# A change to a kernel

A Trainium2 kernel in Tile. Each change is traced through the code before it is run; then its result is given, and at the end why.

## The inputs

The reference program's inputs, by name, type and shape:

~~~text
x: float32 [4, 512, 512]
fside_BxS2xS2_0: float32 [4, 512, 512]
ctx_1024: float32 [4, 512, 256]
L0_attn_in_proj_weight: float32 [2048, 512]
L0_attn_conv1d_weight: float32 [1024, 1, 4]
L0_attn_x_proj_weight: float32 [160, 1024]
L0_attn_dt_proj_weight: float32 [1024, 128]
L0_attn_dt_proj_bias: float32 [1024]
L0_attn_A_log: float32 [1024, 16]
L0_attn_D: float32 [1024]
L0_attn_out_proj_weight: float32 [512, 1024]
L0_ffn_gate_w: float32 [16, 512]
L0_ffn_w1: float32 [16, 128, 512]
L0_ffn_w2: float32 [16, 512, 128]
L0_ffn_w3: float32 [16, 128, 512]
L0_ffn_ws_gate: float32 [512, 512]
L0_ffn_ws_up: float32 [512, 512]
L0_ffn_ws_down: float32 [512, 512]
L0_ffn_shared_gate_w: float32 [1, 512]
~~~

## The kernel

This version passes the check below. Parts that the changes do not touch are left out, as marked.

~~~python
from contextlib import ExitStack
import concourse.bass as bass
import concourse.tile as tile
from concourse import mybir
from concourse.masks import make_identity
from concourse._compat import with_exitstack
F32 = mybir.dt.float32
BF16 = mybir.dt.bfloat16
U32 = mybir.dt.uint32
AF = mybir.ActivationFunctionType
ALU = mybir.AluOpType
AX = mybir.AxisListType
PSUM = bass.MemoryType.PSUM
DRAM = bass.MemoryType.DRAM
P = 128
B = 4
L = 512
DM = 512
NT = L // P
NK = DM // P
DI = 1024
NC = DI // P
DS = 16
DTR = 128
DC = 4
CH = 32
NJ = P // CH
NQ = DI // CH
NQC = P // CH
NG = DS // NJ
NP = 2
NU = NG * NQC // NP
UNITS = [(g + i, p) for g in range(0, NG, 2) for p in range(NQC // NP) for i in range(2)]
GROUPS = [(0, 2), (2, 1), (3, 1)]
BACK_STEPS, FRONT_STEPS, LATE = 165, 110, 100
NB_U = 17
PE, ACT, POOL, SP = "PE", "Activation", "Pool", "SP"
STOP = 1e30
I2 = 256
E = 16
NE = 20
W2 = NK * 2 * P
EPS_LN = 1e-5
EPS_Q = 1e-6
QMAX = 127.0
MAGIC = 12582912.0
def name_of(x):
    return x.tensor.name if hasattr(x, "tensor") else x.name
class Bank:
    def __init__(self, pool, *names):
        self.names, self.held, self.size = [], {}, 0
        self.add(pool, *names)
    def add(self, pool, *names):
        self.names += [(pool, name) for name in names]
        self.size += len(names)
    def take(self, shape, dtype=F32):
        pool, name = self.names.pop(0)
        t = pool.tile(shape, dtype, name=name, tag=name, bufs=1)
        self.held[name_of(t)] = pool, name
        return t
    def done(self, t):
        self.names.append(self.held.pop(name_of(t)))
    def free(self):
        return len(self.names) > 0
    def staged(self, items, product, *stages, freed=1):
        gap = [nothing] * (self.size - freed)
        return staged(items, product, *gap, *stages, every=1 if gap or self.size == freed else freed)
def nothing(item):
    pass
ENGINES_OF = {}
def staged(items, *stages, every=1):
    items = list(items)
    waits = {}
    def step(j):
        for s in reversed(range(len(stages))):
            i, rest = divmod(j - s, every)
            if rest == 0 and 0 <= i < len(items) and stages[s] is not nothing:
                yield s, i
    for j in range((len(items) - 1) * every + len(stages)):
        for s, i in step(j):
            n = PACE.written_so_far()
            waits[i] = stages[s](items[i])
            ENGINES_OF[stages[s].__qualname__] = PACE.engines_since(n)
        after = list(step(j + 1))
        engines = set().union(*(ENGINES_OF.get(stages[s].__qualname__, {"DVE"}) for s, _ in after))
        yield [waits.get(i) for _, i in after] + list(engines)
class Pace:
    FIXED = {"DVE": 60, "Activation": 220, "Pool": 130, "PE": 30, "SP": 60}
    EACH = {"DVE": 1.1, "Activation": 0.92, "Pool": 2.2}
    HOP = 120
    TABLES = {"Exp": 0, "Tanh": 0, "Silu": 1, "Ln": 2}
    SLACK = {"DVE": 200, "Activation": 1500, "Pool": 300, "PE": 4000, "SP": 1000}
    BEHIND = {"DVE": 0, "Activation": 2000, "Pool": 700, "PE": 5500, "SP": 4000}
    def __init__(self, nc):
        self.nc, self.seen, self.table, self.queue = nc, 0, None, 0
        self.engine = dict.fromkeys(self.FIXED, 0)
        self.written, self.read = {}, {}
    def key(self, ap):
        t = ap.bass_ap.tensor
        return t.name, 0 if t.shape[0] == P else ap.bass_ap.offset // (P * DM)
    def take(self, ins):
# ... lines 102 to 110 left out
        keys, outs_ = [self.key(x) for x in ins_], [self.key(x) for x in outs]
        start = max([self.engine[e]] + [self.written.get(k, 0) for k in keys])
        if e != "SP":
            start = max([start] + [max(self.written.get(k, 0), self.read.get(k, 0)) for k in outs_])
        if "DMA" in kind:
            end = start + (950 if e == "Pool" else self.FIXED[e])
# ... lines 117 to 136 left out
        for k in outs_:
            self.written[k] = done
    def update(self):
        ins = self.nc.cur_bb.bb.instructions
        while self.seen < len(ins):
            self.take(ins[self.seen])
            self.seen += 1
    def ready(self, wait):
        if wait is None or isinstance(wait, str):
            return 0
        if callable(wait):
            return 0 if wait() else float("inf")
        if isinstance(wait, (list, tuple)):
            return max([self.ready(w) for w in wait] + [0])
        return self.written.get((name_of(wait), 0), 0)
    def written_so_far(self):
        return len(self.nc.cur_bb.bb.instructions)
    def engines_since(self, n):
        names = {str(x.engine).rsplit(".", 1)[-1] for x in self.nc.cur_bb.bb.instructions[n:]}
        return {e for e in names if e in self.engine}
    def clear(self, wait, late=0):
        self.update()
        now = self.engine["DVE"] + late
        on = engines_in(wait) or {"DVE"}
        return all(self.engine[e] <= now + self.BEHIND[e] for e in on) and self.ready(wait) <= now + min(
            self.SLACK[e] for e in on
        )
def engines_in(wait):
    if isinstance(wait, str):
        return {wait}
    if isinstance(wait, (list, tuple)):
        return set().union(*map(engines_in, wait))
    return set()
def following(b, c, n):
    return (b, c + n) if c + n < NC else (b + 1, c + n - NC)
class Steps:
    def __init__(self, pace, gen):
        self.pace, self.gen, self.wait, self.over, self.written = pace, gen, None, False, 0
        self.due = None
    def go(self):
        if not self.over:
            self.written += 1
            self.wait = next(self.gen, self)
            self.over = self.wait is self
            if self.over:
                self.wait = None
    def go_if_clear(self, due=0):
        if not self.over and self.pace.clear(self.wait, max(0, due - self.written) * LATE):
            self.go()
class Kernel:
    def __init__(self, ctx, tc, args):
# ... lines 188 to 191 left out
        self.const = const = ctx.enter_context(tc.tile_pool(name="const", bufs=1))
        self.dram = ctx.enter_context(tc.tile_pool(name="dram", bufs=1, space=DRAM))
        self.small = ctx.enter_context(tc.tile_pool(name="small", bufs=4))
        self.us = ctx.enter_context(tc.tile_pool(name="us", bufs=NB_U))
        global PACE
        PACE = self.pace = Pace(nc)
        self.ident = const.tile([P, P], F32, name="ident")
        make_identity(nc, self.ident)
        self.identb = const.tile([P, P], BF16, name="identb")
        nc.vector.tensor_copy(self.identb, self.ident)
        self.half = const.tile([P, 4], F32, name="half")
        nc.gpsimd.memset(self.half, 0.5)
        self.mhalf = const.tile([P, 1], F32, name="mhalf")
        nc.gpsimd.memset(self.mhalf, -0.5)
        self.sel = const.tile([P, CH], F32, name="sel")
# ... lines 207 to 209 left out
        T = B * NT
        self.idf = const.tile([P, T, 2], F32, name="idf")
        self.topw = const.tile([P, T, 2], F32, name="topw")
        self.x1 = self.dram.tile([T, P, DM], F32, name="x1")
        self.x2 = self.dram.tile([T, P, DM], F32, name="x2")
        self.x3 = self.dram.tile([T, P, DM], F32, name="x3")
        self.xn_d = [self.dram.tile([n * L, DM], F32, name=f"xn_d{i}") for i, (_, n) in enumerate(GROUPS)]
        self.gz_d = self.dram.tile([B * NC, P, L], F32, name="gz_d")
        self.rows_d = self.dram.tile([B, 2 * DS, L], F32, name="rows_d")
# ... lines 219 to 223 left out
    def ln_stats(self, x):
        nc, small = self.nc, self.small
        stats = small.tile([P, 6], F32, name="ln_stats")
        mv = small.tile([P, 2], F32, name="ln_mv", bufs=8)
        nc.vector.bn_stats(stats, x)
        nc.vector.bn_aggr(mv, stats)
        nc.vector.tensor_scalar_mul(mv[:, 0:1], mv[:, 0:1], -1.0)
        nc.vector.tensor_scalar_add(mv[:, 1:2], mv[:, 1:2], EPS_LN)
        return mv
    def ln_scale(self, mv):
        nc = self.nc
        scale = self.small.tile([P, 2], F32, name="ln_scale", bufs=8)
        nc.gpsimd.tensor_tensor(scale[:, 1:2], mv[:, 1:2], self.mhalf, ALU.pow)
        nc.gpsimd.tensor_mul(scale[:, 0:1], mv[:, 0:1], scale[:, 1:2])
        return scale
    def ln_scaled(self, out, x, scale):
        self.nc.scalar.activation(out, x, AF.Identity, bias=scale[:, 0:1], scale=scale[:, 1:2])
    def transposes(self, tp, x, n):
        for k in range(n):
            self.nc.tensor.transpose(tp[:, k, :], x[:, k * P : (k + 1) * P], self.ident)
    def swish(self, out, t, x):
        self.nc.vector.scalar_tensor_tensor(out, t, 1.0, x, ALU.add, ALU.mult)
    def layernormed(self, b, sb, bank, xnT):
        nc = self.nc
        xs, ln, tp = {}, {}, {}
        def load(t):
            xs[t] = sb.tile([P, DM], F32, name="xin", bufs=4)
            nc.sync.dma_start(xs[t], self.x[b, t * P : (t + 1) * P, :])
        def stats(t):
            ln[t] = self.ln_stats(xs[t])
            return ln[t]
        def scale(t):
            ln[t] = self.ln_scale(ln[t])
            return ln[t]
        def scaled(t):
            self.ln_scaled(xs[t], xs[t], ln[t])
            return xs[t]
        def turn(t):
            tp[t] = bank.take([P, NK, P])
            self.transposes(tp[t], xs[t], NK)
            return tp[t]
        def turned(t):
            nc.scalar.copy(xnT[:, :, t * P : (t + 1) * P], tp[t])
            bank.done(tp[t])
        for t in range(NT):
            load(t)
        yield xs[0]
        for wait in staged(range(NT), stats, scale, scaled, turn, turned):
            yield wait, lambda: bank.free() or any(name_of(x) in bank.held for x in tp.values())
    def in_proj(self, b, bank, xnT, j):
        nc = self.nc
        win = self.win_sb.pop((b, j))
        pj = bank.take([P, L])
        for k in range(NK):
            nc.tensor.matmul(pj, win[:, k, :], xnT[:, k, :], start=(k == 0), stop=(k == NK - 1))
        return pj
    def load_win(self, b, sb, j):
        self.win_sb[b, j] = win = sb.tile([P, NK, P], F32, name="win", bufs=2 if b else 4)
        self.nc.sync.dma_start(win, self.win[j])
    def x_proj_of(self, st, out, part, c):
        w = self.wx_sb[:, :, :DTR] if part == 0 else self.wx_sb[:, :, DTR:]
        self.nc.tensor.matmul(out, w[:, c, :], st["u"][c], start=(c == 0), stop=(c == NC - 1))
    def x_proj(self, st, out, part):
        for c in range(NC):
            self.x_proj_of(st, out, part, c)
    def front(self, b):
        nc, sb, st = self.nc, self.fsb, self.state[b]
        A = self.bank_a
        xnT = sb.tile([P, NK, L], F32, name="xnT", bufs=1)
        yield from self.layernormed(b, sb, A, xnT)
        self.load_win(b, sb, 0)
        self.load_win(b, sb, NC)
        yield lambda: b - 1 in self.started
        for c in range(NC):
# ... lines 298 to 304 left out
            u = self.us.tile([P, L], F32, name="u")
            st["u"].append(u)
            nc.scalar.activation(u, pj, AF.Copy, scale=cw[:, c, DC - 1 : DC])
            v = [None] + [sb.tile([P, L], F32, name=f"tap{j}", tag="xin", bufs=4) for j in range(1, DC)]
# ... lines 309 to 321 left out
            gz = sb.tile([P, L], F32, name="gz", tag="xin", bufs=4)
# ... lines 323 to 339 left out
        dt = self.sb.tile([P, L], F32, name="dt", bufs=1)
# ... lines 341 to 347 left out
        rows = sb.tile([2 * DS, L], F32, name="rows", bufs=1)
# ... lines 349 to 351 left out
        nc.sync.dma_start(self.rows_d[b], rows)
        self.done.add(("rows", b)); print("FRONT",b,getattr(self,"slot",None), self.fronts.written if b else 0)
    def first_front(self, sb, bank):
        nc, st = self.nc, self.state[0]
# ... lines 356 to 365 left out
        def product(c):
            pj[c] = self.in_proj(0, bank, xnT, c)
            self.load_win(0, sb, c + 4)
        def conv(c):
            cw = self.convw_sb
            u = self.us.tile([P, L], F32, name="u")
            nc.scalar.activation(u, pj[c], AF.Copy, scale=cw[:, c, DC - 1 : DC])
            for j in range(1, DC):
                nc.vector.scalar_tensor_tensor(
                    u[:, j:], pj[c][:, : L - j], cw[:, c, DC - 1 - j : DC - j], u[:, j:], ALU.mult, ALU.add
                )
            bank.done(pj[c])
            st["u"].append(u)
        def silu(c):
            nc.scalar.activation(st["u"][c], st["u"][c], AF.Silu, scale=2.0)
        def sums(c):
            self.x_proj_of(st, pdt, 0, c)
            self.x_proj_of(st, pbc[: 2 * DS], 1, c)
        for _ in staged(range(NC), product, conv, silu, nothing, sums):
            pass
        st["dt"] = self.sb.tile([P, L], F32, name="dt", bufs=1)
        nc.scalar.copy(st["dt"], pdt)
        bank.done(pdt)
        rows = sb.tile([2 * DS, L], F32, name="rows", bufs=1)
# ... lines 390 to 395 left out
    def first_gates(self, sb):
        nc = self.nc
        G = self.bank_g
        pz = {}
        def product(c):
            pz[c] = self.in_proj(0, G, self.xnT0, NC + c)
            return pz[c]
        def gate(c):
            if c + 4 < NC:
                self.load_win(0, sb, NC + c + 4)
            pz[c, "g"] = sb.tile([P, L], F32, name="gz0", bufs=3)
            nc.scalar.activation(pz[c, "g"], pz[c], AF.Tanh, scale=0.5)
            return pz[c, "g"]
        def gated(c):
            self.swish(pz[c, "g"], pz[c, "g"], pz[c])
            G.done(pz[c])
            return pz[c, "g"]
        def store(c):
            nc.sync.dma_start(self.gz_d[c], pz[c, "g"])
            self.done.add(("gate", 0, c))
        yield from G.staged(range(NC), product, gate, gated, store, freed=2)
        self.first.close()
    def scan_bc(self, b, g):
        assert ("rows", b) in self.done
        for s in range(2):
            t = self.sb.tile([P, L], F32, name=f"bc{s}{g}", bufs=1)
            src = self.rows_d[b, s * DS : (s + 1) * DS, :].rearrange("(j g) l -> g j l", j=NJ)[g]
            self.nc.sync.dma_start(t, src.unsqueeze(0).to_broadcast([CH, NJ, L]))
            self.state[b]["bc"][s, g] = t
    def delta(self, b, c):
        nc, sb, st = self.nc, self.sb, self.state[b]
        Z = self.bank_a
# ... lines 428 to 433 left out
        e = sb.tile([P, L], F32, name="sp_e", bufs=1)
        w = sb.tile([P, L], F32, name="sp_w", bufs=1)
        r = sb.tile([P, L], F32, name="sp_r", bufs=1)
        dd = sb.tile([P, 2, L], F32, name="dd", bufs=2)
# ... lines 438 to 460 left out
    def spread(self, b, c, p):
        st = self.state[b]
        rep = self.sb.tile([P, NP, 2, L], F32, name="rep", bufs=3)
        for i in range(NP):
            q = p * NP + i
            self.nc.sync.dma_start(
                rep[:, i], st["dd", c][q * CH : (q + 1) * CH].unsqueeze(1).to_broadcast([CH, NJ, 2, L])
            )
        st["rep"][c, p] = rep
    def unit_inputs(self, b, c, n):
        nc, st = self.nc, self.state[b]
        g, p = UNITS[n]
        rep = st["rep"][c, p]
        da = self.pscan.tile([P, NP, L], F32, name="da", bufs=2)
        for i in range(NP):
            q = c * NQC + p * NP + i
            nc.scalar.activation(da[:, i, :], rep[:, i, 0, :], AF.Exp, scale=self.a_sb[:, q, g : g + 1])
        bu = self.sb.tile([P, NP, L], F32, name="bu", bufs=2)
        nc.gpsimd.tensor_mul(bu, st["bc"][0, g].unsqueeze(1).to_broadcast([P, NP, L]), rep[:, :, 1, :])
        st["da"][c, n], st["bu"][c, n] = da, bu
    def unit_scan(self, b, c, n):
        st = self.state[b]
        daf = st["da"][c, n].rearrange("p j l -> p (j l)")
        buf = st["bu"].pop((c, n)).rearrange("p j l -> p (j l)")
        self.nc.vector.tensor_tensor_scan(daf, daf, buf, 0.0, ALU.mult, ALU.add)
    def unit_out(self, b, c, n):
        st = self.state[b]
        g, p = UNITS[n]
        h = self.sb.tile([P, NP, L], F32, name="h", bufs=5)
        self.nc.vector.tensor_mul(h, st["da"].pop((c, n)), st["bc"][1, g].unsqueeze(1).to_broadcast([P, NP, L]))
        st["h"][c, g, p] = h
    def state_sums(self, b, c, g0):
        nc, st = self.nc, self.state[b]
        if g0 == 0:
            st["py"] = self.pscan.tile([P, L], F32, name="py", bufs=1)
            nc.tensor.matmul(st["py"], self.skips.pop((b, c)), st["u"][c], start=True, stop=False)
        py = st["py"]
# ... lines 498 to 506 left out
    def skip(self, b, c):
        if b < B:
            self.skips[b, c] = t = self.sb.tile([P, P], F32, name="skip", bufs=2)
            self.nc.sync.dma_start(t, self.skipw[c])
    def gate(self, b, c):
        st = self.state[b]
        assert ("gate", b, c) in self.done
        st["gz"] = self.sb.tile([P, L], F32, name="gzl", bufs=1)
        self.nc.sync.dma_start(st["gz"], self.gz_d[b * NC + c])
    def gated(self, b, c):
        st = self.state[b]
        self.nc.vector.scalar_tensor_tensor(st["u"][c], st["py"], 0.5, st["gz"], ALU.mult, ALU.mult)
    def back(self, b, G):
        nc, tc, st = self.nc, self.tc, self.state[b]
        with ExitStack() as outer:
            keep = outer.enter_context(tc.tile_pool(name=f"keep{b}", bufs=1, reuse_waits="tile", side="right"))
            xn = keep.tile([P, NT, DM], F32, name="xn")
            with tc.tile_pool(name=f"out{b}", bufs=2, reuse_waits="tile", side="right") as sb:
                wout = sb.tile([P, NC, DM], F32, name="wout", bufs=1)
# ... lines 526 to 530 left out
                def load(t):
                    xr[t] = sb.tile([P, DM], F32, name="xr", bufs=4)
                    nc.sync.dma_start(xr[t], self.x[b, t * P : (t + 1) * P, :])
                def product(t):
                    po[t] = G.take([P, DM])
                    for c in range(NC):
                        nc.tensor.matmul(
                            po[t], st["u"][c][:, t * P : (t + 1) * P], wout[:, c, :], start=(c == 0), stop=(c == NC - 1)
                        )
                    return po[t]
                def added(t):
                    nc.vector.tensor_add(xr[t], xr[t], po[t])
                    G.done(po[t])
                    ln[t] = self.ln_stats(xr[t])
                    return ln[t]
                def scale(t):
                    nc.sync.dma_start(self.x1[b * NT + t], xr[t])
                    ln[t] = self.ln_scale(ln[t])
                    return ln[t]
                def scaled(t):
                    self.ln_scaled(xn[:, t, :], xr[t], ln[t])
                for t in range(NT):
                    load(t)
                    yield
                yield PE, wout, lambda: ("scan", b) in self.done
                yield from G.staged(range(NT), product, added, scale, scaled)
                self.done.add(("out_proj", b))
            with tc.tile_pool(name=f"quant{b}", bufs=2, reuse_waits="tile", side="right") as sb:
                def load(t):
                    nc.sync.dma_start(xr[:, t, :], self.x1[b * NT + t])
                    return xr
                def add(t):
                    nc.gpsimd.tensor_add(xr[:, t, :], xr[:, t, :], xn[:, t, :])
                    return xr
                def store(t):
                    nc.sync.dma_start(self.x2[b * NT + t], xr[:, t, :])
                yield from self.quant_linear(sb, G, xn, self.fsideT[b], DM)
                yield ACT, xn, self.no_table
                self.table = True
# ... lines 570 to 572 left out
                for t in range(NT):
                    nc.gpsimd.tensor_mul(xn[:, t, :I2], xn[:, t, :I2], xn[:, t, I2:])
                    if t % 2:
                        yield xn, POOL
                yield from self.quant_linear(sb, G, xn, self.ctxwT[b], I2)
                xr = sb.tile([P, NT, DM], F32, name="xr2", tag="w", bufs=1)
                yield from staged(range(NT), load, add, store)
        yield from self.moe_front(b, G)
    def quant_linear(self, sb, G, x, wT, width):
        nc, small = self.nc, self.small
        nk = width // P
        amw = small.tile([P, NK], F32, name="amw")[:, :nk]
        amx = small.tile([P, NK], F32, name="amx")[:, :nk]
        w = sb.tile([P, NK, DM], F32, name="w", bufs=1)[:, :nk, :]
        for k in range(nk):
            nc.sync.dma_start(w[:, k, :], wT[k * P : (k + 1) * P, :])
        xT = sb.tile([P, NK, L], F32, name="xT", bufs=1)[:, :nk, :]
        tp = {}
        def turn(k):
            tp[k] = G.take([P, NT, P])
            for t in range(NT):
                nc.tensor.transpose(tp[k][:, t, :], x[:, t, k * P : (k + 1) * P], self.ident)
            return tp[k]
        def largest(k):
            flat = tp[k].rearrange("p t q -> p (t q)")
            nc.vector.tensor_reduce(amx[:, k : k + 1], flat, AX.X, ALU.max, apply_absolute_value=True)
            nc.scalar.copy(xT[:, k, :], flat)
            G.done(tp[k])
            return w
        def largest_w(k):
            nc.vector.tensor_reduce(amw[:, k : k + 1], w[:, k, :], AX.X, ALU.max, apply_absolute_value=True)
        yield PE, x
        yield from G.staged(range(nk), turn, largest, largest_w)
        s = small.tile([P, NK], F32, name="s")[:, :nk]
        rs = small.tile([P, NK], F32, name="rs")[:, :nk]
# ... lines 608 to 617 left out
        ds = sb.tile([P, NK, P], F32, name="ds", bufs=1)
# ... lines 619 to 621 left out
        wsc = small.tile([P, 4], F32, name="wsc")
        rwsc = small.tile([P, 4], F32, name="rwsc")
        xsc = small.tile([P, NT], F32, name="xsc")
        rxsc = small.tile([P, NT], F32, name="rxsc")
        ps = {}
        def scale(sc, rsc):
            nc.vector.tensor_scalar(sc, sc, EPS_Q, 1.0 / QMAX, ALU.max, ALU.mult)
            nc.vector.reciprocal(rsc, sc)
        def scaled(src, d):
            ps = G.take([P, nk, P])
            for k in range(nk):
                nc.tensor.matmul(ps[:, k, :], src[k], d[:, k, :], start=True, stop=True)
            return ps
        def flat(ps):
            return ps.rearrange("p k q -> p (k q)")
        def w_rows(o):
            ps[o] = scaled([w[:, k, o * P : (o + 1) * P] for k in range(nk)], ds)
            return ps[o]
        def w_largest(o):
            nc.vector.tensor_reduce(wsc[:, o : o + 1], flat(ps[o]), AX.X, ALU.max, apply_absolute_value=True)
            G.done(ps[o])
        yield from G.staged(range(4), w_rows, w_largest)
        scale(wsc, rwsc)
        yield ACT, rwsc
        drs = sb.tile([P, NK, P], F32, name="drs", tag="ds", bufs=1)
        for k in range(nk):
            nc.scalar.activation(drs[:, k, :], self.ident, AF.Copy, scale=rs[:, k : k + 1])
        def row_of(cols):
            pr = G.take([P, 4, P])
            for j in range(4):
                nc.tensor.matmul(
                    pr[:, j, :], cols[:, j : j + 1].to_broadcast([P, P]), self.ident, start=True, stop=True
                )
            return pr
        def kept(pr, name):
            out = sb.tile([P, DM], F32, name=name, bufs=1)
            nc.scalar.copy(out, pr.rearrange("p j q -> p (j q)"))
            G.done(pr)
            return out
# ... lines 661 to 667 left out
        wqT = sb.tile([P, NK, DM], BF16, name="wqT", bufs=1)[:, :nk, :]
        xqT = sb.tile([P, NK, L], BF16, name="xqT", bufs=1)[:, :nk, :]
        xq = {}
        def w_scaled(k):
            nc.vector.scalar_tensor_tensor(
                w[:, k, :], w[:, k, :], s[:, k : k + 1], rwsc_row, ALU.mult, ALU.mult
            )
            return w
        def w_magic(k):
            nc.scalar.activation(w[:, k, :], w[:, k, :], AF.Copy, bias=MAGIC)
        def w_integer(k):
            nc.scalar.activation(wqT[:, k, :], w[:, k, :], AF.Copy, bias=-MAGIC)
        def x_rows(t):
            ps[t] = scaled([xT[:, k, t * P : (t + 1) * P] for k in range(nk)], drs)
            return ps[t]
        def x_largest(t):
            one = slice(t, t + 1)
            nc.vector.tensor_reduce(xsc[:, one], flat(ps[t]), AX.X, ALU.max, apply_absolute_value=True)
            scale(xsc[:, one], rxsc[:, one])
            return rxsc
        def x_magic(t):
            nc.scalar.activation(
                x[:, t, DM - width :], flat(ps[t]), AF.Copy, bias=MAGIC, scale=rxsc[:, t : t + 1]
            )
            G.done(ps[t])
        def x_integer(t):
            xq[t] = sb.tile([P, DM], BF16, name="xq")[:, :width]
            nc.scalar.activation(xq[t], x[:, t, DM - width :], AF.Copy, bias=-MAGIC)
            return xq[t]
        def x_turned(t):
            ps[t] = G.take([P, nk, P], BF16)
            for k in range(nk):
                nc.tensor.transpose(ps[t][:, k, :], xq[t][:, k * P : (k + 1) * P], self.identb)
            return ps[t]
        def x_kept(t):
            nc.scalar.copy(xqT[:, :, t * P : (t + 1) * P], ps[t])
            G.done(ps[t])
        yield from G.staged(range(NT), x_rows, x_largest, x_magic, freed=2)
        rounded = staged(range(nk), w_scaled, w_magic, w_integer)
        for wait in G.staged(range(NT), lambda t: None, x_integer, x_turned, x_kept):
            yield wait, next(rounded, None)
        for wait in rounded:
            yield wait
        def product(t):
            ps[t] = G.take([P, DM])
            for k in range(nk):
                nc.tensor.matmul(
                    ps[t], xqT[:, k, t * P : (t + 1) * P], wqT[:, k, :], start=(k == 0), stop=(k == nk - 1)
                )
            return ps[t]
        def out(t):
            nc.vector.scalar_tensor_tensor(x[:, t, :], ps[t], xsc[:, t : t + 1], wsc_row, ALU.mult, ALU.mult)
            G.done(ps[t])
        yield PE, wqT, xqT
        yield from G.staged(range(NT), product, out)
    def moe_front(self, b, G):
        nc, tc = self.nc, self.tc
        group = max(i for i, (first, _) in enumerate(GROUPS) if first <= b)
        first = GROUPS[group][0]
        with tc.tile_pool(name=f"moe{b}", bufs=2, reuse_waits="tile", side="right") as sb:
            gate = sb.tile([P, NK, E + 1], F32, name="gate", bufs=1)
            nc.sync.dma_start(gate, self.gatew)
            xnT = sb.tile([P, NK, L], F32, name="xnT3", bufs=1)
            w2 = sb.tile([P, NE - E, DM], F32, name="ws2", bufs=1)
            ws, xr, ln, ps = {}, {}, {}, {}
            def load(t):
                xr[t] = sb.tile([P, DM], F32, name="xr3", bufs=4)
                nc.sync.dma_start(xr[t], self.x2[b * NT + t])
            def stats(t):
                ln[t] = self.ln_stats(xr[t])
                return ln[t]
            def scale(t):
                ln[t] = self.ln_scale(ln[t])
                return ln[t]
            def scaled(t):
                self.ln_scaled(xr[t], xr[t], ln[t])
                return xr[t]
            def turn(t):
                r = (b - first) * L + t * P
                nc.sync.dma_start(self.xn_d[group][r : r + P, :], xr[t])
                ps[t] = G.take([P, NK, P])
                self.transposes(ps[t], xr[t], NK)
                return ps[t]
            def turned(t):
                nc.scalar.copy(xnT[:, :, t * P : (t + 1) * P], ps[t])
                G.done(ps[t])
            def weights(e):
                if e < NE - E:
                    ws[e] = sb.tile([P, W2], F32, name="ws13")
                    nc.sync.dma_start(ws[e], self.wexp[(E + e) * P : (E + e + 1) * P, :W2])
            for t in range(NT):
                load(t)
            yield xr[0]
            yield from staged(range(NT), stats, scale, scaled, turn, turned)
            weights(0)
            weights(1)
            for e in range(NE - E):
                nc.sync.dma_start(w2[:, e, :], self.wexp[(E + e) * P : (E + e + 1) * P, W2:])
            sg = yield from self.route(sb, G, b, xnT, gate)
            hs = {}
            def up(e):
                ps[e] = G.take([P, L])
                for k in range(NK):
                    o = (2 * k + 1) * P
                    nc.tensor.matmul(ps[e], ws[e][:, o : o + P], xnT[:, k, :], start=(k == 0), stop=(k == NK - 1))
                weights(e + 2)
                return ps[e]
            def gate_of(e):
                ps[e, "g"] = G.take([P, L])
                for k in range(NK):
                    o = 2 * k * P
                    nc.tensor.matmul(
                        ps[e, "g"], ws[e][:, o : o + P], xnT[:, k, :], start=(k == 0), stop=(k == NK - 1)
                    )
                return ps[e, "g"]
            def silu(e):
                hs[e] = sb.tile([P, L], F32, name="hsh", bufs=4)
                nc.scalar.activation(hs[e], ps[e, "g"], AF.Tanh, scale=0.5)
                return hs[e]
            def swish(e):
                self.swish(hs[e], hs[e], ps[e, "g"])
                G.done(ps[e, "g"])
            def times(e):
                nc.vector.scalar_tensor_tensor(hs[e], hs[e], 0.5, ps[e], ALU.mult, ALU.mult)
                G.done(ps[e])
                return hs[e]
            yield from staged(range(NE - E), gate_of, silu, swish, up, times, every=2)
            def down(t):
                ps[t] = G.take([P, DM])
                for e, h in hs.items():
                    nc.tensor.matmul(
                        ps[t], h[:, t * P : (t + 1) * P], w2[:, e, :], start=(e == 0), stop=(e == NE - E - 1)
                    )
                return ps[t], xr[t]
            def add(t):
                nc.vector.scalar_tensor_tensor(xr[t], ps[t], sg[:, t : t + 1], xr[t], ALU.mult, ALU.add)
                G.done(ps[t])
                return xr[t]
            def store(t):
                nc.sync.dma_start(self.x3[b * NT + t], xr[t])
            for t in range(NT):
                load(t)
            yield PE, list(hs.values())
            yield from G.staged(range(NT), down, add, store)
        self.done.add(("moe", b))
    def route(self, sb, G, b, xnT, gate):
# ... lines 814 to 825 left out
        lg = sb.tile([P, NT, E + 1], F32, name="lg")
        nc.vector.tensor_copy(lg, pl[:, :, : E + 1])
        G.done(pl)
        m = sb.tile([P, NT], F32, name="rt_m")
        nc.vector.tensor_reduce(m, lg[:, :, :E], AX.X, ALU.max, negate=True)
        p = sb.tile([P, NT, E + 1], F32, name="rt_p")
# ... lines 832 to 836 left out
        sg = sb.tile([P, NT], F32, name="sg")
# ... lines 838 to 842 left out
        top = sb.tile([P, NT, 8], F32, name="rt_top")
        idx = sb.tile([P, NT, 8], U32, name="rt_idx")
        for t in range(NT):
            nc.vector.max(top[:, t, :], p[:, t, :E])
            nc.vector.max_index(idx[:, t, :], top[:, t, :], p[:, t, :E])
            if t % 2:
                yield
        nc.vector.tensor_copy(self.idf[:, b * NT : (b + 1) * NT, :], idx[:, :, 0:2])
        nc.vector.tensor_add(m, top[:, :, 0], top[:, :, 1])
        nc.vector.reciprocal(m, m)
        nc.vector.tensor_mul(
            self.topw[:, b * NT : (b + 1) * NT, :], top[:, :, 0:2], m.unsqueeze(2).to_broadcast([P, NT, 2])
        )
        self.done.add(("route", b))
        return sg
    def experts(self, sb, group, bank, ahead):
        nc = self.nc
        first, n = GROUPS[group]
        T, t0 = n * NT, first * NT
        NS = 2 * T + E - 1
        yield lambda: ("route", first + n - 1) in self.done
        pos = sb.tile([P, T, 2], U32, name=f"pos{group}", bufs=1)
        tok = sb.tile([P, NS], U32, name=f"tok{group}", bufs=1)
        wrow = sb.tile([P, NS], U32, name=f"wrow{group}", bufs=1)
        yield from self.sort(sb, bank, t0, T, pos, tok, wrow)
        y_d = self.dram.tile([NS * P, DM], F32, name=f"y_d{group}")
        yield from self.expert_tiles(sb, bank, ahead, NS, tok, wrow, self.xn_d[group], y_d)
        yield lambda: ("moe", first + n - 1) in self.done
        xr, ys = {}, {}
        def load(t):
            xr[t] = sb.tile([P, DM], F32, name="xr4", tag="xs")
            nc.sync.dma_start(xr[t], self.x3[t0 + t])
            ys[t] = sb.tile([P, 2, DM], F32, name="yg", tag="wx")
            for i in range(2):
                nc.gpsimd.indirect_dma_start(
                    out=ys[t][:, i, :],
                    out_offset=None,
                    in_=y_d,
                    in_offset=bass.IndirectOffsetOnAxis(ap=pos[:, t, i : i + 1], axis=0),
                )
            return ys[t], xr[t]
        def add(t):
            for i in range(2):
                nc.vector.scalar_tensor_tensor(
                    xr[t], ys[t][:, i, :], self.topw[:, t0 + t, i : i + 1], xr[t], ALU.mult, ALU.add
                )
            return xr[t]
        def store(t):
            b, r = divmod(t0 + t, NT)
            nc.sync.dma_start(self.out[b, r * P : (r + 1) * P, :], xr[t])
        yield from staged(range(T), load, add, store)
    def sort(self, sb, G, t0, T, pos, tok, wrow):
        nc = self.nc
        NS = 2 * T + E - 1
        def iota(name, pattern, base, mult):
            n = 1
            for _, size in pattern:
                n *= size
            t = sb.tile([P, n], F32, name=name, bufs=1)
            nc.gpsimd.iota(
                t, pattern=pattern, base=base, channel_multiplier=mult, allow_small_or_imprecise_dtypes=True
            )
            return t
        iota_e = iota("iota_e", [[1, E]], 0, 0)
        iota_p = iota("iota_p", [[1, P]], 0, 0)
        iota_s = iota("iota_s", [[1, NS]], 0, 0)
        tokf = iota("tokf", [[P, T]], 0, 1)
        lane = iota("lane", [[0, 1]], 0, 1)
        lower = sb.tile([P, P], F32, name="lower", bufs=1)
        nc.gpsimd.memset(lower, 1.0)
        nc.gpsimd.affine_select(lower, lower, [[1, P]], ALU.is_gt, 0.0, base=0, channel_multiplier=-1)
        ones = sb.tile([P, P], F32, name="ones", bufs=1)
        nc.gpsimd.memset(ones, 1.0)
        keep = sb.tile([P, E, T], F32, name="keep", bufs=1)
        nc.gpsimd.memset(keep, 1.0)
        nc.gpsimd.memset(keep[:, :, 0:1], 0.0)
        mk = [sb.tile([P, T, E], F32, name=f"mk{i}", bufs=1) for i in range(2)]
        for i in range(2):
            nc.vector.tensor_tensor(
                mk[i],
                iota_e.unsqueeze(1).to_broadcast([P, T, E]),
                self.idf[:, t0 : t0 + T, i : i + 1].to_broadcast([P, T, E]),
                ALU.is_equal,
            )
        both = sb.tile([P, T, E], F32, name="both", bufs=1)
        nc.vector.tensor_add(both, mk[0], mk[1])
        yield both, G.free
        flat = both.rearrange("p t e -> p (t e)")
        pr = G.take([P, 2, T, E])
        nc.tensor.matmul(pr[:, 0].rearrange("p t e -> p (t e)"), lower, flat, start=True, stop=True)
        nc.tensor.matmul(pr[:, 1].rearrange("p t e -> p (t e)"), ones, flat, start=True, stop=True)
        yield pr
        early = sb.tile([P, T, E], F32, name="early", bufs=1)
        nc.vector.tensor_copy(early, pr[:, 0])
        tot = sb.tile([P, E, T], F32, name="tot", tag="both", bufs=1)
        nc.vector.tensor_copy(tot, pr[:, 1].rearrange("p t e -> p e t"))
        G.done(pr)
        run = sb.tile([P, E, T], F32, name="run", bufs=1)
        nc.vector.tensor_tensor_scan(
# ... lines 942 to 949 left out
        n = sb.tile([P, E], F32, name="n_tiles", bufs=1)
        nc.vector.tensor_scalar(n, run[:, :, T - 1], (P - 1) / 2.0, 1.0 / P, ALU.add, ALU.mult)
        nc.vector.tensor_scalar(n, n, MAGIC, -MAGIC, ALU.add, ALU.add)
        end = sb.tile([P, E], F32, name="end", bufs=1)
        nc.vector.tensor_tensor_scan(end, ones[:, :E], n, 0.0, ALU.mult, ALU.add)
        first = sb.tile([P, E], F32, name="first", bufs=1)
        nc.vector.tensor_sub(first, end, n)
        nc.vector.tensor_scalar_mul(first, first, float(P))
        past = sb.tile([P, NS, E], F32, name="past", tag="wx")
# ... lines 959 to 964 left out
        ex = sb.tile([P, NS], F32, name="ex", bufs=1)
# ... lines 966 to 973 left out
        posf = sb.tile([P, T, 2], F32, name="posf", bufs=1)
# ... lines 975 to 978 left out
        sl = sb.tile([P, T, 2], F32, name="sl", bufs=1)
        nc.vector.tensor_scalar(sl, posf, -(P - 1) / 2.0, 1.0 / P, ALU.add, ALU.mult)
        nc.vector.tensor_scalar(sl, sl, MAGIC, -MAGIC, ALU.add, ALU.add)
        rm = sb.tile([P, T, 2], F32, name="rm", bufs=1)
# ... lines 983 to 985 left out
        for t in range(T):
            for i in range(2):
                at_r = sb.tile([P, P], F32, name="at_r", bufs=2)
                nc.vector.tensor_scalar(at_r, iota_p, rm[:, t, i : i + 1], None, ALU.is_equal)
                at_s = sb.tile([P, NS], F32, name="at_s", bufs=2)
# ... lines 991 to 999 left out
    def expert_tiles(self, sb, bank, ahead, NS, tok, wrow, xn_d, y_d):
        nc = self.nc
        xs, ws = {}, {}
        few = min(ahead, 3)
        def load(s):
            xs[s] = sb.tile([P, DM], F32, name="xs")
# ... lines 1006 to 1011 left out
            ws[s] = sb.tile([P, W2 + DM], F32, name="wx")
# ... lines 1013 to 1018 left out
        def steps(s):
# ... lines 1020 to 1023 left out
            xT = sb.tile([P, NK, P], F32, name="xT", bufs=few)
# ... lines 1025 to 1034 left out
            h = sb.tile([P, P], F32, name="hs", bufs=few)
# ... lines 1036 to 1044 left out
            y = sb.tile([P, DM], F32, name="ys", bufs=few)
# ... lines 1046 to 1051 left out
        while ended < NS:
            while loaded < NS and loaded - ended < ahead:
                load(loaded)
                loaded += 1
            while started < loaded and len(going) < bank.size:
                going.append(Steps(self.pace, steps(started)))
                started += 1
            self.pace.update()
            one = min(going, key=lambda g: self.pace.ready(g.wait))
            yield one.wait
            one.go()
# ... lines 1063 to 1065 left out
    def run(self, ctx):
        nc, tc = self.nc, self.tc
        self.ps = ctx.enter_context(tc.tile_pool(name="ps", bufs=1, space=PSUM, side="right"))
        self.bank_a = Bank(self.ps, "bank_a")
        self.bank_g = Bank(self.ps, "bank_b", "bank_g")
        scan = ExitStack()
        self.pscan = scan.enter_context(tc.tile_pool(name="pscan", bufs=1, space=PSUM))
        w = scan.enter_context(tc.tile_pool(name="w1", bufs=1))
        self.sb = scan.enter_context(tc.tile_pool(name="sb1", bufs=2))
        self.convw_sb = w.tile([P, NC, DC], F32, name="convw_sb")
        nc.sync.dma_start(self.convw_sb, self.convw)
        nc.vector.tensor_scalar_mul(self.convw_sb, self.convw_sb, 0.5)
        self.bdt_sb = w.tile([P, NC], F32, name="bdt_sb")
        nc.sync.dma_start(self.bdt_sb, self.bdt)
        self.a_sb = w.tile([P, NQ, NG], F32, name="a_sb")
        nc.sync.dma_start(self.a_sb, self.alog)
        nc.scalar.activation(self.a_sb, self.a_sb, AF.Exp)
        nc.vector.tensor_scalar(self.a_sb, self.a_sb, -1.0, -1e-27, ALU.mult, ALU.min)
        self.wx_sb = w.tile([P, NC, DTR + 2 * DS], F32, name="wx_sb")
        self.wdt_sb = w.tile([P, DI], F32, name="wdt_sb")
        self.win_sb = {}
        with tc.tile_pool(name="front", bufs=2) as fsb:
            self.fsb = fsb
            self.first = ExitStack()
            sb = self.first.enter_context(tc.tile_pool(name="first", bufs=1))
            self.xnT0 = sb.tile([P, NK, L], F32, name="xnT0", bufs=1)
            bank = Bank(self.ps, "bank_a", "bank_b", "bank_g")
            bank.add(self.pscan, "py")
            self.first_front(sb, bank)
            self.deltas, self.copies = {}, []
            for c in range(2):
                self.steps_of(0, c)
                self.skip(0, c)
            self.end(self.deltas[0, 0])
            for p in range(NQC // NP):
                self.spread(0, 0, p)
            self.copies.append((0, 1, 0))
            self.fronts = Steps(self.pace, (w for b in range(1, B) for w in self.front(b)))
            self.unit_inputs(0, 0, 0)
            pool = ctx.enter_context(ExitStack())
            routed = self.rts = Steps(self.pace, self.first_experts())
            backs = self.bks = Steps(self.pace, self.backs(pool))
            backs.due = lambda slot: BACK_STEPS * max(0, slot / (NC * NU) - 1)
            routed.due = lambda slot: 308 * max(0, slot / (NC * NU) - 3)
            self.fronts.due = lambda slot: FRONT_STEPS * slot / (NC * NU)
            self.scan_batch(0, [Steps(self.pace, self.first_gates(sb))])
            for b in range(1, B - 1):
                self.scan_batch(b, [backs])
            assert self.fronts.over
        self.done.add("fronts")
        self.scan_batch(B - 1, [backs, routed])
        self.finish(B - 1, 0)
        self.finish(B - 1, 1)
        print("SCAN END routed", routed.written)
        scan.close()
        ps = ctx.enter_context(tc.tile_pool(name="ps2", bufs=1, space=PSUM, reuse_waits="tile"))
        self.bank_g.add(ps, "bank_0")
        self.bank_a.add(ps, "bank_1")
        bank = Bank(ps, "bank_2", "bank_3", "bank_4")
        last = ctx.enter_context(tc.tile_pool(name="last", bufs=8, reuse_waits="tile"))
        steps = [backs, routed, Steps(self.pace, self.experts(last, 2, bank, 8))]
        while steps:
            self.table = False
            self.pace.update()
            one = min(steps, key=lambda x: self.pace.ready(x.wait))
            assert self.pace.ready(one.wait) < float("inf")
            one.go()
            if one.over:
                steps.remove(one)
        self.in_order()
    def backs(self, stack):
        for b in range(B):
            if b == B - 2:
                yield lambda: "fronts" in self.done
                self.esb = stack.enter_context(self.tc.tile_pool(name="experts", bufs=2, side="right"))
                self.done.add("pool")
            yield from self.back(b, self.bank_g); print("BACK",b,getattr(self,"slot",None),self.bks.written)
    def first_experts(self):
        yield lambda: "pool" in self.done
        for group in range(2):
            print("ROUTED", self.slot, self.rts.written)
            yield from self.experts(self.esb, group, self.bank_a, 2)
            print("ROUTED", self.slot, self.rts.written)
    def no_table(self):
        return not self.table
    def end(self, steps):
        while not steps.over:
            self.table = False
            steps.go()
    def in_order(self):
        last = {}
        info = mybir.DependencyInfo(mybir.DependencyClass.NoSync, mybir.DependencyReason.DATA)
        for ins in list(self.nc.cur_bb.bb.instructions):
            if type(ins).__name__.startswith("BassTile"):
                continue
            prev = last.get(ins.engine)
            if prev is not None:
                self.tc.add_manual_dep(ins, prev.name, info, reason="order")
            last[ins.engine] = ins
    def finish(self, b, n):
        if n == 0:
            self.state_sums(b, NC - 1, NG // 2)
        elif n == 1:
            self.gated(b, NC - 1)
            self.done.add(("scan", b))
    def scan_batch(self, b, beside):
        self.started.add(b)
        for i in range(NC * NU):
            c, n = divmod(i, NU)
            self.table = False
            self.slot = b * NC * NU + i
            nb, nc = following(b, c, (n + 1) // NU)
            if nb < B:
                self.unit_inputs(nb, nc, (n + 1) % NU)
            if n == 4:
                self.state_sums(b, c, 0)
            if n == 0 and c:
                self.state_sums(b, c - 1, NG // 2)
            if b and not c:
                self.finish(b - 1, n)
            self.more(beside)
            self.unit_scan(b, c, n)
            if n == 1 and c:
                self.gated(b, c - 1)
            self.more(beside)
            self.unit_out(b, c, n)
            if n == 2:
                self.gate(b, c)
                self.steps_of(*following(b, c, 2))
            if n == 5:
                self.skip(*following(b, c, 2))
# ... lines 1197 to 1199 left out
            while self.copies:
                db, dc, p = self.copies[0]
                if db < B:
                    late = (db, dc) == following(b, c, 1) and n == NU - 2 + p or (db, dc) == (b, c)
                    if late:
                        self.end(self.deltas[db, dc])
                    elif not self.deltas[db, dc].over or self.pace.ready(self.state[db]["dd", dc]) > self.pace.engine["DVE"]:
                        break
                    self.spread(db, dc, p)
# ... lines 1209 to 1213 left out
    def steps_of(self, b, c):
        if b < B:
            self.deltas[b, c] = Steps(self.pace, self.delta(b, c))
    def more(self, beside):
        for x in [*self.deltas.values(), self.fronts, *beside, self.fronts, *beside]:
            x.go_if_clear(x.due(self.slot) if x.due else 0)
@with_exitstack
def decoder_layer(ctx: ExitStack, tc: tile.TileContext, args):
    Kernel(ctx, tc, args).run(ctx)
# ... lines 1223 to 1248 left out
def kernel(**inputs):
    import numpy as np
    import concourse.bacc as bacc
    from concourse.bass_utils import run_bass_kernel_spmd
    ins = _laid_out({name: np.asarray(a) for name, a in inputs.items()})
    nc = bacc.Bacc("TRN2", target_bir_lowering=False, num_devices=1)
    args = {
        name: nc.dram_tensor(f"in_{name}", a.shape, mybir.dt.from_np(a.dtype), kind="ExternalInput").ap()
        for name, a in ins.items()
    }
    args["out"] = nc.dram_tensor("out_0", (B, L, DM), F32, kind="ExternalOutput").ap()
# ... lines 1260 to 1264 left out
~~~

## The check

Each version is built for the chip and then run in the instruction-level simulator with its race detector on. The run must end, and the outputs must be finite and agree with the reference within bounds. A version can fail by a data race, a semaphore race, a deadlock, NaN or inf, wrong values, a read of memory that it has not written, or a refusal by the build. The simulator fills memory that was never written with NaN and refuses most reads of bytes that still belong to an earlier tile. Tile gives a tile its slot at its first write; tiles of one tag take their slots in the order in which the code first writes them, while other ready work may be reordered; a deadlock over slots is found when the kernel is built.

## Change 1, to the kernel above

~~~diff
--- before.py
+++ after.py
@@ -31,7 +31,7 @@
 NP = 2
 NU = NG * NQC // NP
 UNITS = [(g + i, p) for g in range(0, NG, 2) for p in range(NQC // NP) for i in range(2)]
-GROUPS = [(0, 2), (2, 1), (3, 1)]
+GROUPS = [(0, 2), (2, 2)]
 BACK_STEPS, FRONT_STEPS, LATE = 165, 110, 100
 NB_U = 17
 PE, ACT, POOL, SP = "PE", "Activation", "Pool", "SP"
@@ -890,7 +890,7 @@
         def store(t):
             b, r = divmod(t0 + t, NT)
             nc.sync.dma_start(self.out[b, r * P : (r + 1) * P, :], xr[t])
-        yield from staged(range(T), load, add, store)
+        yield from staged(range(T), load, *[nothing] * (ahead // 2), add, store)
     def sort(self, sb, G, t0, T, pos, tok, wrow):
         nc = self.nc
         NS = 2 * T + E - 1
@@ -1123,7 +1123,7 @@
         self.bank_a.add(ps, "bank_1")
         bank = Bank(ps, "bank_2", "bank_3", "bank_4")
         last = ctx.enter_context(tc.tile_pool(name="last", bufs=8, reuse_waits="tile"))
-        steps = [backs, routed, Steps(self.pace, self.experts(last, 2, bank, 8))]
+        steps = [backs, routed, Steps(self.pace, self.experts(last, 1, bank, 8))]
         while steps:
             self.table = False
             self.pace.update()
@@ -1142,10 +1142,7 @@
             yield from self.back(b, self.bank_g); print("BACK",b,getattr(self,"slot",None),self.bks.written)
     def first_experts(self):
         yield lambda: "pool" in self.done
-        for group in range(2):
-            print("ROUTED", self.slot, self.rts.written)
-            yield from self.experts(self.esb, group, self.bank_a, 2)
-            print("ROUTED", self.slot, self.rts.written)
+        yield from self.experts(self.esb, 0, self.bank_a, 2)
     def no_table(self):
         return not self.table
     def end(self, steps):
~~~

### Trace

1. The diff, hunk by hunk.
 - `GROUPS = [(0, 2), (2, 2)]`: changes `self.xn_d`, `moe_front`'s `group`/`first`, and `T`, `NS`, `t0` of the last group.
 - `staged(range(T), load, *[nothing] * (ahead // 2), add, store)`: changes the trace order of loads, adds and stores on tags `xs` and `wx`.
 - `self.experts(last, 1, bank, 8)`: the group index in the `last` pool, with its `pos1`, `tok1`, `wrow1`, `y_d1`.
 - `first_experts`: runs group 0 only, in `self.esb`, with `ahead` 2.

2. Grouping. `xn_d` becomes two DRAM tiles of 2·512 = 1024 rows. In `moe_front`, b=2 gives group 1, first 2, rows 0..511; b=3 gives rows 512..1023. Both fit. Group 1 has T=8, t0=8, NS=16+15=31, so `self.x3[t0 + t]`, `topw` and `idf` run over 8..15 of 16 entries. These T and NS are the ones group 0 already had. The printed `pr` in `sort` takes 2·8·16·4 = 1024 bytes, half a bank. Parts of `sort` and `expert_tiles` are left out and are not guessed at.

3. Does group 1 read `xn_d[1]` before b=3 has written it? `experts` yields `lambda: ("route", first + n - 1) in self.done`, which is route 3. `backs` runs b in order, and `turn` writes `xn_d` before `self.route`, so all eight stores precede the gathers in the trace. The final combine likewise waits for `("moe", 3)`, so that the `x3` stores are traced first.

4. Can the final loop trip `assert self.pace.ready(one.wait) < float("inf")`? Group 1 waits on `backs`, which does not wait on group 1. `self.table = False` on each trip clears `no_table`, and `fronts` is in `done`. `bank_a` belongs to `routed`, and `bank_2`, `bank_3` and `bank_4` of `ps2` belong to the last group. No circular callable wait appears in printed lines.

5. Space in `last`: `wx` is 8·6144 bytes and `xs` 8·2048, unchanged. `past` is 31·16·4 = 1984 bytes, below 6144. The T-sized tiles such as `keep`, `mk` and `run` grow by 256 bytes each. The growth is small, and no total can be formed from the printed lines.

6. The new gap, for the `last` pool: `ahead // 2` = 4, so load is stage 0, add stage 5, store stage 6. `staged` walks stages in reverse: trip j traces store(j−6), add(j−5), load(j). With T=8 there are eight `xr4` tiles on eight slots, so load(7) takes the eighth slot and no tile is reused within the combine. The `yg` tiles also number eight on eight slots of `wx`.

7. The new gap, for `self.esb`: the pool is opened with `name="experts", bufs=2`, and `xr4` has `tag="xs"` without its own `bufs`, hence two slots. `ahead // 2` = 1, so load is stage 0, add stage 2, store stage 3.
 - j=0: load(0), first slot.
 - j=1: load(1), second slot.
 - j=2: add(0), load(2).
 - j=3: store(0), add(1), load(3).
 In the old order trip 2 traced store(0), add(1), load(2), so the slot's last reader came before the new load. Now load(2) stands before store(0).

8. Is `ys` stuck as well? add(0), the only reader of `ys[0]`, precedes load(2) in trip 2, so two `wx` slots are enough there.

9. Can the scheduler lift store(0) ahead of load(2)'s first write? The loads `nc.sync.dma_start(xr[t], self.x3[t0 + t])` and the stores `nc.sync.dma_start(self.out[...], xr[t])` are both on SP. `self.in_order()` walks every instruction of `cur_bb` and calls `self.tc.add_manual_dep(ins, prev.name, info, reason="order")` for neighbours on one engine. SP is thereby fixed in trace order: store(0) follows load(2). The freedom to reorder other ready work is gone.

10. The cycle: load(2) needs a slot of `xs`. `xr[0]` is released only after its last accessor, store(0); store(0) is behind load(2) on SP. `xr[1]` does not help: store(1) is traced in trip 4, later still. Both slots are held and no third exists. Group 0 has T=8, so trip 2 is always reached.

11. Weighing: grouping, DRAM ranges and callable waits close. The slot cycle in group 0's combine does not depend on timing, and slot cycles are detected while building, before the simulator runs. The forecast is a deadlock over the two `xs` slots in the `experts` pool, with load(2) waiting for store(0).

Verdict before the run: it deadlocks (chance of passing: 4 in 100).

### Result

The version deadlocked.

~~~text
DeadlockException: Deadlock detected!
Tile xr4_8714 (needed by I-8715, InstDMACopy from kernel.py::874) is waiting for a slot of tag 'xs' of pool 'experts' (bufs=2); all of that tag's slots are held by xr4_8668, xr4_8677.
Tile yg_8778 (needed by I-8781, InstDMACopy from kernel.py::877) is waiting for a slot of tag 'wx' of pool 'experts' (bufs=2); all of that tag's slots are held by yg_8716, yg_8758.
If the tiles on a line above must be live at the same time, raise bufs= for their tag or give some of them another tag.
  line 1257, in kernel: with tile.TileContext(nc) as tc:
~~~

## Trying a fix

Steps 7 to 10 found it: xr4_8714 is load(2), and xr4_8668 and xr4_8677 are `xr[0]` and `xr[1]`, the two holders of `xs`. The wx line follows from it: yg_8716 belongs to load(2). Two slots allow a gap of `ahead - 2`, which is zero.

~~~diff
--- before.py
+++ after.py
@@ -891,5 +891,5 @@
             b, r = divmod(t0 + t, NT)
             nc.sync.dma_start(self.out[b, r * P : (r + 1) * P, :], xr[t])
-        yield from staged(range(T), load, *[nothing] * (ahead // 2), add, store)
+        yield from staged(range(T), load, *[nothing] * min(ahead // 2, ahead - 2), add, store)
     def sort(self, sb, G, t0, T, pos, tok, wrow):
         nc = self.nc
~~~

With `ahead` 2 the gap is 0, so trip 2 traces store(0), add(1), load(2), and each load follows the store that frees its slot. With `ahead` 8 the gap stays 4 and needs six of eight slots. The larger last group is untested beyond the old deadlock: its T-sized tiles add some 256 bytes each to `last`, and its left-out lines could hide a fault. Both risks look small. Chance of passing: 88 in 100.

The patched version passed the check.

The run confirms the repair for the check; the patched version was not run on a chip. It cures the fault: in trip 2 store(0) again stands before load(2). Group 0's combine gives up its empty stage and returns to the order before the change, while the last group keeps four and the regrouping stays. The forecast's doubts about the larger last group and left-out lines did not come true. No other printed place needs mending.

## Why change 1 failed

The rule comes from the code and the message: where an engine's order is fixed, the last use of a tile must not stand behind the load that needs its slot, whether on the same engine, as the store and the load do here on SP, or through a chain of waits. Before the change no empty stage lay between `load` and `add`, so store(t−2) was written before load(t), and two slots sufficed.

On a chip. The build stops while the instructions are being ordered, so no program exists and nothing reaches a chip.

The trace in hindsight. The forecast hit the real cause. Steps 7, 9 and 10 decided it, and they hold. Step 8 is right that add(0) precedes load(2), but did not follow the stall on to `wx`: load(4) needs add(2), which needs the blocked load(2), and that fits the message's second line. The patched version keeps the regrouping, so the doubts of steps 2 to 5 about grouping, waits and space are settled for the check. Steps 2 and 5 leaned on partly left-out `sort` and `expert_tiles`.

To carry over. When empty stages are added to a software pipeline whose instructions are pinned in order per engine, count for each pool that runs it whether a tile's last reader is still written before the load that reuses its slot, if both are on one engine; if they are on different engines, see whether that reader waits, through any chain, for the load. Do it with the smallest `bufs`, here 2.
